# A change to a kernel

A Trainium2 kernel in raw Bass. Each change is traced through the code before it is run; then its result is given, and at the end why.

## The inputs

The reference program's inputs, by name, type and shape:

~~~text
x: float32 [32, 64, 256]
ctx_2048: float32 [32, 64, 256]
mask_1xSxS2_ff0: float32 [1, 64, 64]
L0_attn_Wq: float32 [256, 256]
L0_attn_Wk: float32 [256, 128]
L0_attn_Wv: float32 [256, 128]
L0_attn_Wo: float32 [256, 256]
L0_attn_lam_q1: float32 [8]
L0_attn_lam_k1: float32 [8]
L0_attn_lam_q2: float32 [8]
L0_attn_lam_k2: float32 [8]
L0_attn_g: float32 [16]
L0_xattn_W: float32 [64, 64]
L0_ffn_select_weight: float32 [8, 256, 8]
L0_ffn_select_mean_diff: float32 [8, 256]
L0_ffn_imp_center: float32 [8]
L0_ffn_imp_slope: float32 [8]
L0_ffn_lora_update: float32 [8, 256, 8]
L0_ffn_lora_degen: float32 [8, 256, 8]
L0_ffn_bias_w: float32 [8, 256]
L0_ffn_debias_w: float32 [8, 256]
L1_attn_A_log: float32 [32]
L1_attn_D: float32 [32]
L1_attn_B_w: float32 [64, 256]
L1_attn_B_b: float32 [64]
L1_attn_C_w: float32 [64, 256]
L1_attn_C_b: float32 [64]
L1_attn_dt_w: float32 [32, 256]
L1_attn_dt_b: float32 [32]
L1_attn_out_w: float32 [256, 256]
L1_attn_out_b: float32 [256]
L1_xattn_Wq: float32 [256, 2048]
L1_xattn_bq: float32 [2048]
L1_xattn_Wk: float32 [256, 512]
L1_xattn_bk: float32 [512]
L1_xattn_Wv: float32 [256, 512]
L1_xattn_bv: float32 [512]
L1_xattn_Wo: float32 [2048, 256]
L1_xattn_qn_w: float32 [128]
L1_xattn_kn_w: float32 [128]
L1_ffn_Wg: float32 [8, 256, 256]
L1_ffn_Wu: float32 [8, 256, 256]
L1_ffn_Wd: float32 [8, 256, 256]
L1_ffn_Ga: float32 [2, 256, 64]
L1_ffn_Gb: float32 [2, 64, 256]
L1_ffn_Ua: float32 [2, 256, 64]
L1_ffn_Ub: float32 [2, 64, 256]
L1_ffn_Da: float32 [2, 256, 64]
L1_ffn_Db: float32 [2, 64, 256]
L1_ffn_Wr: float32 [256, 8]
L1_ffn_temperature: float32 [1]
~~~

## The kernel

This version passes the check below. Parts that the changes do not touch are left out, as marked.

~~~python
import math
from contextlib import ExitStack
import numpy as np
import concourse.bass as bass
from concourse import mybir
F32 = mybir.dt.float32
BF16 = mybir.dt.bfloat16
ALU = mybir.AluOpType
ACT = mybir.ActivationFunctionType
AX = mybir.AxisListType
P = 128
BATCH, SEQ, E = 32, 64, 256
TILES = BATCH * SEQ // P
PAIRS = TILES // 2
KC = E // P
LN_EPS = 1e-5
FLT_MAX = 3.4028235e38
MASKED = -1.0e30
EXP_LN = "natural_log_exp_and_others"
class Core:
    def __init__(self, nc, ctx, dram):
        self.nc, self.ctx, self.dram = nc, ctx, dram
        self.psum = ctx.enter_context(nc.psum_tensor("psum", [P, 8, 512], F32))
        self.x = self.sb("x", [P, TILES, E])
        self.context = self.sb("context", [P, TILES, E])
        self.row_stats = self.sb("row_stats", [P, TILES, 6])
        self.ident = self.sb("ident", [P, P])
        self.context_loaded = ctx.enter_context(nc.semaphore("context_loaded"))
        self.semaphores = []
    def sb(self, name, shape, dtype=F32):
        return self.ctx.enter_context(self.nc.sbuf_tensor(name, shape, dtype))
    def sem(self, name):
        self.semaphores.append(self.nc.alloc_semaphore(name=name))
        return self.semaphores[-1]
# ... lines 35 to 38 left out
    def sems(self, name, count):
        return [self.sem(f"{name}{j}") for j in range(count)]
def chunked(weight):
    return weight.rearrange("(c p) o -> p c o", p=P)
class RowNorm:
    def __init__(self, core, stage, scope):
        nc = core.nc
        sb = lambda name, shape: scope.enter_context(nc.sbuf_tensor(f"{stage}_{name}", shape, F32))
        self.core = core
        self.sum2, self.half = sb("sum2", [P, TILES]), sb("half", [P, TILES])
        self.spread, self.mean = sb("spread", [P, TILES]), sb("mean", [P, TILES])
# ... lines 50 to 56 left out
    def on_vector(self, dve):
# ... lines 58 to 66 left out
        nc.vector.scalar_tensor_tensor(self.var[:], self.spread[:], 1.0 / E, self.half[:], ALU.mult, ALU.add).then_inc(self.var_ready, 1)
    def on_scalar(self, act):
        nc = self.core.nc
        act.wait_ge(self.var_ready, 1)
        nc.scalar.activation(self.log_var[:], self.var[:], ACT.Ln, bias=self.eps[:]).then_inc(self.log_ready, 1)
        act.wait_ge(self.log_ready, 1)
        nc.scalar.activation(self.rstd[:], self.log_var[:], ACT.Exp, scale=-0.5).then_inc(self.ready, 1)
    def normalise(self, out, t):
        return self.core.nc.vector.tensor_scalar(
            out, self.core.x[:, t, :], self.mean[:, bass.ts(t, 1)], self.rstd[:, bass.ts(t, 1)],
            ALU.subtract, ALU.mult)
def load_inputs(core):
# ... lines 79 to 81 left out
    x_loaded = core.sems("x_loaded", parts)
    ident_loaded = core.sem("ident_loaded")
    stats_done = core.sem("first_stats_done")
    with nc.Block() as block:
        @block.sync
        def _(sp):
# ... lines 88 to 90 left out
            sp.dma_start(core.ident[:], dram["ident"]).then_inc(ident_loaded, 16)
            sp.dma_start(core.context[:], dram["ctx"].rearrange("(t p) e -> p t e", p=P)).then_inc(core.context_loaded, 16)
            sp.wait_ge(ident_loaded, 16)
            sp.wait_ge(stats_done, TILES)
        @block.vector
        def _(dve):
            for g in range(parts):
                dve.wait_ge(x_loaded[g], 16)
                for t in range(g * per, (g + 1) * per):
                    nc.vector.bn_stats(core.row_stats[:, t, :], core.x[:, t, :]).then_inc(stats_done, 1)
# ... lines 101 to 106 left out
            sp.dma_start(core.dram["out"].rearrange("(t p) e -> p t e", p=P), core.x[:]).then_inc(stored, 16)
            sp.wait_ge(stored, 16)
D_HEADS, D_KV_HEADS, D_HD = 16, 8, 8
D_DV = 2 * D_HD
LAMBDA_INIT = 0.8 - 0.6 * math.exp(-0.3 * 12)
RMS_EPS = 1e-6
def differential_attention(core):
    nc, dram, ps, ident = core.nc, core.dram, core.psum, core.ident
    with ExitStack() as scope:
        sb = lambda name, shape, dt=F32: scope.enter_context(nc.sbuf_tensor(f"da_{name}", shape, dt))
        sem = lambda name: core.sem(f"da_{name}")
        ln = RowNorm(core, "da", scope)
        w_qk = sb("w_qk", [P, KC, 6 * P])
        w_v = sb("w_v", [P, KC, P])
        w_o = sb("w_o", [P, KC, E])
        gain = sb("gain", [P, 1])
        rotary = sb("rotary", [P, 2, 3 * P])
        head_mask = sb("head_mask", [P, D_HEADS])
        causal = sb("causal", [P, 8 * SEQ], BF16)
        ident_bf = sb("ident_bf", [P, P], BF16)
# ... lines 127 to 160 stand in the diff
                             (head_mask[:], dram["da_head_mask"]), (causal[:], dram["causal"]), (ident_bf[:], dram["ident_bf"]),
                             (lam_in[:], dram["da_lam"]), (w_o[:], chunked(dram["da_w_o"])), (gain[:], dram["da_gain"]),
                             ):
                sp.dma_start(out, src).then_inc(loaded, 16)
            sp.wait_ge(loaded, LOADS)
        @block.gpsimd
        def _(pool):
# ... lines 168 to 221 stand in the diff
            nc.vector.memset(rms_eps[:], RMS_EPS)
            dve.wait_ge(loaded, LOADS)
            nc.vector.tensor_tensor(lam_prod[:], lam_in[:, 0:2], lam_in[:, 2:4], ALU.mult).then_inc(lam_steps, 1)
            dve.wait_ge(lam_steps, 1)
            nc.vector.tensor_reduce(lam_dot[:], lam_prod[:], AX.X, ALU.add).then_inc(lam_dots, 1)
            for c in range(KC):
                nc.vector.tensor_scalar(w_o[:, c], w_o[:, c], gain[:], 1.0 - LAMBDA_INIT, ALU.mult, ALU.mult).then_inc(wo_scaled, 1)
            dve.wait_ge(lam_exps, 1)
            nc.vector.tensor_tensor(lam[:], lam_exp[:, 0:1], lam_exp[:, 1:2], ALU.subtract).then_inc(lam_steps, 1)
            dve.wait_ge(lam_steps, 2)
# ... lines 232 to 368 stand in the diff
MAX_ROW = 96
STACK_ROWS = MAX_ROW + PARTS
RING = 3
V_COLS = 32
SELU_SCALE, SELU_ALPHA = 1.0507009873554805, 1.6732632423543772
def split_parts(core):
    nc, dram = core.nc, core.dram
    with ExitStack() as scope:
        sb = lambda name, shape, dt=F32: scope.enter_context(nc.sbuf_tensor(f"sp_{name}", shape, dt))
        sem = lambda name: core.sem(f"sp_{name}")
        ln = RowNorm(core, "sp", scope)
        rows = sb("rows", [P, 2, E])
        rest = sb("rest", [P, 2, 2, E])
        parts = sb("parts", [P, 2, 2, PARTS, E], BF16)
        rows_ready, high_ready, rest_ready, mid_ready, low_ready = (
            sem("rows_ready"), sem("high_ready"), sem("rest_ready"), sem("mid_ready"), sem("low_ready"))
        stored = core.sems("sp_stored", 2)
        scaled_ready = sem("scaled_ready")
        STORES = 2 * PARTS * 16
        block = scope.enter_context(nc.Block())
        def source(kind, u, t):
            return rows[:, u, :] if kind == 0 else core.context[:, t, :]
        @block.vector
        def _(dve):
            ln.on_vector(dve)
            dve.wait_ge(ln.ready, 1)
            nc.vector.tensor_scalar(ln.rstd[:], ln.rstd[:], C_HD ** -0.5, None, ALU.mult).then_inc(scaled_ready, 1)
            dve.wait_ge(scaled_ready, 1)
            with dve.Fori(0, PAIRS) as i:
                for u in range(2):
                    dve.wait_ge(low_ready, 2 * (2 * i + u) + 1)
                    ln.normalise(rows[:, u], 2 * i + u).then_inc(rows_ready, 1)
        @block.scalar
        def _(act):
            ln.on_scalar(act)
            act.wait_ge(core.context_loaded, 16)
            with act.Fori(0, PAIRS) as i:
                for u in range(2):
# ... lines 407 to 409 left out
                    for kind in range(2):
                        nc.scalar.copy(parts[:, u, kind, 0], source(kind, u, t)).then_inc(high_ready, 1)
                    for kind in range(2):
                        act.wait_ge(rest_ready, 2 * t + (kind + 1))
                        nc.scalar.copy(parts[:, u, kind, 1], rest[:, u, kind]).then_inc(mid_ready, 1)
        @block.gpsimd
        def _(pool):
            pool.sem_inc(low_ready, 2 * 2 - 1)
            with pool.Fori(0, PAIRS) as i:
                for u in range(2):
                    t = 2 * i + u
                    for kind in range(2):
                        pool.wait_ge(high_ready, 2 * t + (kind + 1))
                        nc.gpsimd.tensor_tensor(rest[:, u, kind], source(kind, u, t), parts[:, u, kind, 0], ALU.subtract).then_inc(rest_ready, 1)
                    for kind in range(2):
                        pool.wait_ge(mid_ready, 2 * t + (kind + 1))
                        pool.wait_ge(rest_ready, 2 * t + (kind + 1))
                        nc.gpsimd.tensor_tensor(parts[:, u, kind, 2], rest[:, u, kind], parts[:, u, kind, 1], ALU.subtract).then_inc(low_ready, 1)
# ... lines 428 to 441 left out
def feature_attention(core):
    nc, dram, ps, ident = core.nc, core.dram, core.psum, core.ident
    split_parts(core)
    with ExitStack() as scope:
        sb = lambda name, shape, dt=F32: scope.enter_context(nc.sbuf_tensor(f"fa_{name}", shape, dt))
        sem = lambda name: core.sem(f"fa_{name}")
        ident_bf = sb("ident_bf", [P, P], BF16)
# ... lines 449 to 451 left out
        values = sb("values", [P, RING, 2, 2 * C_HEADS, V_COLS])
# ... lines 453 to 457 left out
        probs = sb("probs", [P, 4, 2, 2, E])
        mixedT = sb("mixedT", [P, 2, E])
        inv = sb("inv", [P, 2 * C_HEADS])
# ... lines 461 to 466 left out
        values_psum, values_ready = sem("values_psum"), sem("values_ready")
# ... lines 468 to 470 left out
        scored, exp_done, mixed_done, mixedT_ready = sem("scored"), sem("exp_done"), sem("mixed_done"), sem("mixedT_ready")
        mixed_rows, inv_ready, mixed_ready = sem("mixed_rows"), sem("inv_ready"), sem("mixed_ready")
        mixed_turned, mixed_c_ready, projected = sem("mixed_turned"), sem("mixed_c_ready"), sem("projected")
        below_ready, above_ready, exp_below_ready, selu_ready = sem("below_ready"), sem("above_ready"), sem("exp_below_ready"), sem("selu_ready")
        x_ready, stats_done = sem("x_ready"), sem("stats_done")
# ... lines 476 to 519 left out
        def _(dve):
# ... lines 521 to 523 left out
            def maxima(t, b):
                for h in range(C_HEADS):
                    dve.wait_ge(max_scored, 16 * t + (8 * b + h + 1))
                    nc.vector.tensor_reduce(neg_max[:, b, :, h], ps[:, h % 2, :].rearrange("p (q k) -> p q k", q=2),
                                            AX.X, ALU.max, negate=True).then_inc(max_taken, 1)
                dve.wait_ge(max_taken, 16 * t + (8 * b + 8))
                k = 2 * t + (b + 1)
                nc.vector.tensor_copy(max_parts[:, b, :, 0], neg_max[:, b]).then_inc(max_high, 1)
                dve.wait_ge(max_high, k)
                nc.vector.tensor_tensor(max_rest[:, b], neg_max[:, b], max_parts[:, b, :, 0], ALU.subtract).then_inc(max_left, 1)
                dve.wait_ge(max_left, k)
                nc.vector.tensor_copy(max_parts[:, b, :, 1], max_rest[:, b]).then_inc(max_mid, 1)
                dve.wait_ge(max_mid, k)
                nc.vector.tensor_tensor(max_parts[:, b, :, 2], max_rest[:, b], max_parts[:, b, :, 1], ALU.subtract).then_inc(max_split, 1)
# ... lines 538 to 571 left out
        def _(act):
# ... lines 573 to 580 left out
            def exponentials(t, b, g):
                act.wait_ge(scored, 8 * t + (4 * b + g + 1))
                act.wait_ge(mixed_done, 4 * t + (2 * b + g // 2 + 1))
                nc.scalar.activation(probs[:, g].rearrange("p h k q -> p h (k q)"), ps[:, 2 + 2 * (g % 2):4 + 2 * (g % 2), :], ACT.Exp).then_inc(exp_done, 1)
# ... lines 585 to 619 left out
        def _(pe):
# ... lines 621 to 650 left out
            def score(t, slot, b, g):
                pe.wait_ge(exp_done, 8 * t + (4 * b + g + 1))
                for h in range(2):
                    for k in range(2):
                        done = nc.tensor.matmul(ps[:, 2 + 2 * (g % 2) + h, k * E:(k + 1) * E],
                                                k_stack[0:STACK_ROWS, slot, b, 2 * g + h, k * P:(k + 1) * P],
                                                q_stack[0:STACK_ROWS, slot, b, 2 * g + h, :], start=True, stop=True)
                done.then_inc(scored, 1)
# ... lines 659 to 712 left out
F_N, F_S, F_H = 8, 8, 8
F_SEL, F_UPD = F_N * F_S, F_N * F_H
F_IN = F_SEL + F_N + F_UPD
F_MEAN, F_UPD_AT = F_SEL, F_SEL + F_N
F_ROWS = 96
WIDE = 4
EXP_LIMIT = 87.0
def selected_update(core):
    nc, dram, ps, ident = core.nc, core.dram, core.psum, core.ident
    with ExitStack() as scope:
        sb = lambda name, shape, dt=F32: scope.enter_context(nc.sbuf_tensor(f"ff_{name}", shape, dt))
        sem = lambda name: core.sem(f"ff_{name}")
        ln = RowNorm(core, "ff", scope)
# ... lines 726 to 728 left out
        center, slope, first = sb("center", [P, F_N]), sb("slope", [P, F_N]), sb("first", [P, F_N])
        ones = sb("ones", [P, P])
        shift_parts, shift = sb("shift_parts", [P, KC, F_IN]), sb("shift", [P, F_IN])
        xn, xT = sb("xn", [P, WIDE, E]), sb("xT", [P, WIDE, E])
        proj = sb("proj", [P, TILES, F_IN])
        squares = sb("squares", [P, TILES, F_SEL])
# ... lines 735 to 740 left out
        xn_ready, xT_psum, xT_ready, projected, proj_ready = (sem(n) for n in ("xn_ready", "xT_psum", "xT_ready", "projected", "proj_ready"))
        squares_ready, gate_step, z_ready, gate_exp, hot_ready = (sem(n) for n in ("squares_ready", "gate_step", "z_ready", "gate_exp", "hot_ready"))
        chosen_ready, bias_ready, turned, chosenT_ready, moved_ready, back, x_ready, stats_done = (
# ... lines 744 to 893 left out
S_HD = E // S_HEADS
LEVELS = SEQ.bit_length() - 1
def state_space(core):
    nc, dram, ps, ident = core.nc, core.dram, core.psum, core.ident
    with ExitStack() as scope:
        sb = lambda name, shape, dt=F32: scope.enter_context(nc.sbuf_tensor(f"ss_{name}", shape, dt))
        sem = lambda name: core.sem(f"ss_{name}")
        ln = RowNorm(core, "ss", scope)
# ... lines 902 to 907 left out
        xn, xT = sb("xn", [P, 2, E]), sb("xT", [P, 2, E])
# ... lines 909 to 911 left out
        same, same_dot = sb("same", [P, TILES, P]), sb("same_dot", [P, TILES])
# ... lines 913 to 919 left out
        xn_ready, xT_psum, xT_ready, projected, bc_ready, dt_raw, scored, scores_ready = (
            sem(n) for n in ("xn_ready", "xT_psum", "xT_ready", "projected", "bc_ready", "dt_raw", "scored", "scores_ready"))
        soft_step, tail_exp, tail_log, rate_ready, dA_ready, spans_psum, decay_ready, own_step = (
            sem(n) for n in ("soft_step", "tail_exp", "tail_log", "rate_ready", "dA_ready", "spans_psum", "decay_ready", "own_step"))
        pool_step, inputs_ready, own_ready, biased, level_ready, level_psum, outputs_ready, y_psum, yT_ready, out_psum, x_ready, stats_done = (
            sem(n) for n in ("pool_step", "inputs_ready", "own_ready", "biased", "level_ready", "level_psum", "outputs_ready",
                             "y_psum", "yT_ready", "out_psum", "x_ready", "stats_done"))
        LOADS = 10 * 16
        by_head = lambda a: a.rearrange("p (h d) -> p h d", d=S_HD)
# ... lines 929 to 1084 left out
G_HEADS, G_KV, G_HD = 16, 4, 128
G_GROUP = G_HEADS // G_KV
Q_COLS, KV_COLS = G_HEADS * G_HD, G_KV * G_HD
G_CHUNK = Q_COLS // G_KV
def grouped_attention(core):
    nc, dram, ps, ident = core.nc, core.dram, core.psum, core.ident
    with ExitStack() as scope:
        sb = lambda name, shape, dt=F32: scope.enter_context(nc.sbuf_tensor(f"ga_{name}", shape, dt))
        sem = lambda name: core.sem(f"ga_{name}")
        ln = RowNorm(core, "ga", scope)
        w_q, w_k, w_v = sb("w_q", [P, KC, Q_COLS]), sb("w_k", [P, KC, KV_COLS]), sb("w_v", [P, KC, KV_COLS])
        w_o = sb("w_o", [P, G_HEADS, E])
# ... lines 1097 to 1099 left out
        ones, rms_eps = sb("ones", [P, P]), sb("rms_eps", [P, 1])
        xn, xT, ctxT = sb("xn", [P, E]), sb("xT", [P, E]), sb("ctxT", [P, KC, P])
        q, squares = sb("q", [P, Q_COLS]), sb("squares", [P, Q_COLS])
# ... lines 1103 to 1106 left out
        values = sb("values", [P, 2, KV_COLS])
        scoresT = sb("scoresT", [P, G_HEADS * SEQ])
        probs = sb("probs", [P, G_HEADS, SEQ])
        top, total, inv = sb("top", [P, G_HEADS]), sb("total", [P, G_HEADS]), sb("inv", [P, G_HEADS])
        probsT = sb("probsT", [P, G_HEADS * SEQ])
        mixedT = sb("mixedT", [P, G_HEADS, P])
        loaded, consts_set, zeroed, ctx_ready = sem("loaded"), sem("consts_set"), sem("zeroed"), sem("ctx_ready")
        xn_ready, xT_psum, xT_ready, q_psum, q_ready, squares_ready, q_sums, q_logs, q_invs, diag_ready, qT_psum, qT_ready = (
            sem(n) for n in ("xn_ready", "xT_psum", "xT_ready", "q_psum", "q_ready", "squares_ready", "q_sums", "q_logs", "q_invs",
                             "diag_ready", "qT_psum", "qT_ready"))
        k_psum, k_ready, k_squared, k_sums, k_logs, k_invs, kT_ready, v_psum, v_ready = (
            sem(n) for n in ("k_psum", "k_ready", "k_squared", "k_sums", "k_logs", "k_invs", "kT_ready", "v_psum", "v_ready"))
        scored, scoresT_ready, turned, masked, top_ready, shifted, exp_done, totals, inv_ready, probs_ready = (
            sem(n) for n in ("scored", "scoresT_ready", "turned", "masked", "top_ready", "shifted", "exp_done", "totals", "inv_ready", "probs_ready"))
        probsT_psum, probsT_ready, mixed_psum, mixed_ready, out_psum, x_ready, stats_done = (
            sem(n) for n in ("probsT_psum", "probsT_ready", "mixed_psum", "mixed_ready", "out_psum", "x_ready", "stats_done"))
        LOADS = 11 * 16
        block = scope.enter_context(nc.Block())
        def pipeline(eng, project, step):
            project(0)
            with eng.Fori(0, TILES - 1) as t:
                step(t, True)
            step(TILES - 1, False)
# ... lines 1130 to 1408 left out
M_EXPERTS, M_FF = 8, 256
# ... lines 1410 to 1414 left out
    nc, dram, ps, ident = core.nc, core.dram, core.psum, core.ident
    with ExitStack() as scope:
        sb = lambda name, shape, dt=F32: scope.enter_context(nc.sbuf_tensor(f"mo_{name}", shape, dt))
        sem = lambda name: core.sem(f"mo_{name}")
        ln = RowNorm(core, "mo", scope)
        weights = [sb(name, [P, M_EXPERTS, KC, M_FF]) for name in ("w_gate", "w_up", "w_down")]
# ... lines 1421 to 1424 left out
        temperature, first = sb("temperature", [P, 1]), sb("first", [P, M_EXPERTS])
        xn, xT_now, xT = sb("xn", [P, 2, E]), sb("xT_now", [P, 2, E]), sb("xT", [P, KC, TILES * P])
# ... lines 1427 to 1430 left out
        loaded, folded_psum, folded, xn_ready, xT_psum, xT_ready, xT_kept, routed, logits_ready, route_step, inverted = (
            sem(n) for n in ("loaded", "folded_psum", "folded", "xn_ready", "xT_psum", "xT_ready", "xT_kept", "routed", "logits_ready", "route_step", "inverted"))
# ... lines 1433 to 1655 left out
def decoder(nc, dram, stages=None):
    with ExitStack() as ctx:
        for name in ("q_parts", "k_parts"):
            dram[name] = nc.dram_tensor(name, (STACK, BATCH * C_HEADS, E), BF16, kind="Internal").ap()
        core = Core(nc, ctx, dram)
# ... lines 1661 to 1666 left out
        if stages is not None and 6 not in stages:
# ... lines 1668 to 1673 left out
    scale = np.float32(D_HD ** -0.5)
    return np.stack([np.concatenate([t * scale, t * scale, t], axis=1) for t in (cos, sin)], axis=1).astype(np.float32)
def swapped(w):
    rows = w.shape[0]
# ... lines 1678 to 1684 left out
    rows = np.arange(P)
# ... lines 1686 to 1697 left out
        "causal": np.tile(tri, (2, 8)),
# ... lines 1699 to 1704 left out
    spread = lambda v: np.broadcast_to(v[None], (P, v.shape[0]))
# ... lines 1706 to 1720 left out
        half = 1 << level
# ... lines 1722 to 1740 left out
def kernel(**inputs):
# ... lines 1742 to 1745 left out
    dram = {n: nc.dram_tensor(f"in_{n}", v.shape, mybir.dt.from_np(v.dtype), kind="ExternalInput").ap() for n, v in arrays.items()}
    dram["out"] = nc.dram_tensor("out", (BATCH * SEQ, E), F32, kind="ExternalOutput").ap()
# ... lines 1748 to 1750 left out
~~~

## The check

Each version is built for the chip and then run in the instruction-level simulator with its race detector on. The run must end, and the outputs must be finite and agree with the reference within bounds. A version can fail by a data race, a semaphore race, a deadlock, NaN or inf, wrong values, a read of memory that it has not written, or a refusal by the build. The simulator fills memory that was never written with NaN and refuses most reads of bytes that still belong to an earlier tile.

## Change 1, to the kernel above

~~~diff
--- before.py
+++ after.py
@@ -127,34 +127,43 @@
         lam_in = sb("lam_in", [P, 4, D_HD])
         lam_prod, lam_dot, lam_exp, lam = sb("lam_prod", [P, 2, D_HD]), sb("lam_dot", [P, 2]), sb("lam_exp", [P, 2]), sb("lam", [P, 1])
         rms_eps = sb("rms_eps", [P, 1])
-        xn = sb("xn", [P, 2, E])
-        xT = sb("xT", [P, 2, E])
-        rot_a, rot_b, rot = sb("rot_a", [P, 2, 3 * P]), sb("rot_b", [P, 2, 3 * P]), sb("rot", [P, 2, 3 * P])
-        keys = sb("keys", [P, 2, D_HEADS, P])
-        values = sb("values", [P, 2, 2, D_KV_HEADS, 64])
-        top = sb("top", [P, 2, 2, D_HEADS])
-        probs = sb("probs", [P, 2, 2, D_HEADS * SEQ])
-        probsT = sb("probsT", [P, 2, 2, D_HEADS * SEQ])
-        headsT = sb("headsT", [P, 2, 1024])
-        inv = sb("inv", [P, 2, 2, D_HEADS])
-        part0, part1 = sb("part0", [P, 2, E]), sb("part1", [P, 2, E])
-        attn, squares, scaled = sb("attn", [P, 2, E]), sb("squares", [P, 2, E]), sb("scaled", [P, 2, E])
-        square_sum, rms_log, rms_inv = sb("square_sum", [P, 2, D_HEADS]), sb("rms_log", [P, 2, D_HEADS]), sb("rms_inv", [P, 2, D_HEADS])
-        attnT = sb("attnT", [P, 2, E])
+        xn, xT = sb("xn", [P, E]), sb("xT", [P, E])
+        rot_a, rot_b, rot = sb("rot_a", [P, 3 * P]), sb("rot_b", [P, 3 * P]), sb("rot", [P, 3 * P])
+        keys = sb("keys", [P, D_HEADS, P])
+        kept = sb("kept", [P, TILES, 2, P])
+        values = sb("values", [P, 2, D_KV_HEADS, 64])
+        top = sb("top", [P, 2, D_HEADS])
+        probs = sb("probs", [P, 2, D_HEADS * SEQ])
+        probsT = sb("probsT", [P, 2, D_HEADS * SEQ])
+        headsT = sb("headsT", [P, 1024])
+        inv = sb("inv", [P, 2, D_HEADS])
+        part0, part1 = sb("part0", [P, E]), sb("part1", [P, E])
+        attn, squares, scaled = sb("attn", [P, E]), sb("squares", [P, E]), sb("scaled", [P, E])
+        square_sum, rms_log, rms_inv = sb("square_sum", [P, D_HEADS]), sb("rms_log", [P, D_HEADS]), sb("rms_inv", [P, D_HEADS])
+        attnT = sb("attnT", [P, E])
         loaded = sem("loaded")
-        consts_set, lam_ready, lam_dots, lam_exps, wo_scaled = sem("consts_set"), sem("lam_ready"), sem("lam_dots"), sem("lam_exps"), sem("wo_scaled")
-        lam_steps = sem("lam_steps")
-        xn_ready, xT_psum, xT_ready = sem("xn_ready"), sem("xT_psum"), sem("xT_ready")
-        projected, rot_parts, rot_ready, values_ready, keys_ready = sem("projected"), sem("rot_parts"), sem("rot_ready"), sem("values_ready"), sem("keys_ready")
-        scored, top_raw, top_ready = core.sems("da_scored", 2), sem("top_raw"), sem("top_ready")
-        shifted, exp_done = core.sems("da_shifted", 2), core.sems("da_exp_done", 2)
-        probsT_psum, probsT_ready = core.sems("da_probsT_psum", 2), core.sems("da_probsT_ready", 2)
-        heads_psum, headsT_ready, heads_rows = sem("heads_psum"), sem("headsT_ready"), sem("heads_rows")
-        inv_ready, inv_lam, parts_ready, attn_ready, squares_ready, square_sums = sem("inv_ready"), sem("inv_lam"), sem("parts_ready"), sem("attn_ready"), sem("squares_ready"), sem("square_sums")
-        rms_logs, rms_ready, scaled_ready = sem("rms_logs"), sem("rms_ready"), sem("scaled_ready")
-        attnT_psum, attnT_ready, out_psum, x_ready, stats_done = sem("attnT_psum"), sem("attnT_ready"), sem("out_psum"), sem("x_ready"), sem("stats_done")
+        consts_set, lam_ready, lam_dots, lam_exps, wo_scaled, lam_steps = (
+            sem(n) for n in ("consts_set", "lam_ready", "lam_dots", "lam_exps", "wo_scaled", "lam_steps"))
+        xn_ready, xT_psum, xT_ready, projected, v_kept, rot_parts, rot_ready, values_ready, keys_ready = (
+            sem(n) for n in ("xn_ready", "xT_psum", "xT_ready", "projected", "v_kept", "rot_parts", "rot_ready", "values_ready", "keys_ready"))
+        scored, top_raw, top_ready, shifted, exp_done, probsT_psum, probsT_ready = (
+            core.sems("da_" + n, 2) for n in ("scored", "top_raw", "top_ready", "shifted", "exp_done", "probsT_psum", "probsT_ready"))
+        heads_psum, headsT_ready, heads_rows, inv_ready, inv_lam, parts_ready, attn_ready, squares_ready, square_sums = (
+            sem(n) for n in ("heads_psum", "headsT_ready", "heads_rows", "inv_ready", "inv_lam", "parts_ready", "attn_ready", "squares_ready", "square_sums"))
+        rms_logs, rms_ready, scaled_ready, attnT_psum, attnT_ready, out_psum, x_ready, stats_done = (
+            sem(n) for n in ("rms_logs", "rms_ready", "scaled_ready", "attnT_psum", "attnT_ready", "out_psum", "x_ready", "stats_done"))
         LOADS = 9 * 16
         block = scope.enter_context(nc.Block())
+        def pipeline(eng, turn):
+            first, last = 1, TILES - 3
+            for t in range(-3, first):
+                turn(t, lambda k: 0 <= k < TILES)
+            with eng.Fori(first, last) as t:
+                turn(t, lambda k: True)
+            for t in range(last, TILES + 1):
+                turn(t, lambda k: 0 <= k < TILES)
+        def started(t, first):
+            return not isinstance(t, int) or t >= first
         @block.sync
         def _(sp):
             for out, src in ((w_qk[:], chunked(dram["da_w_qk"])), (w_v[:], chunked(dram["da_w_v"])), (rotary[:], dram["rotary"]),
@@ -168,54 +177,75 @@
             nc.gpsimd.memset(values[:], 0.0).then_inc(consts_set, 1)
             pool.wait_ge(consts_set, 1)
             for half in range(2):
-                ones = values[64 * half:64 * half + 64, :, :, :, half * 17 + D_DV:half * 17 + D_DV + 1]
+                ones = values[64 * half:64 * half + 64, :, :, half * 17 + D_DV:half * 17 + D_DV + 1]
                 nc.gpsimd.memset(ones, 1.0).then_inc(consts_set, 1)
-            with pool.Fori(0, PAIRS) as i:
-                for u in range(2):
-                    n = pool.snap(2 * i + (u + 1))
-                    pool.wait_ge(rot_ready, n)
+            pool.wait_ge(consts_set, 3)
+            def turn(t, valid):
+                if valid(t):
+                    pool.wait_ge(v_kept, t + 1)
+                    if started(t, 1):
+                        pool.wait_ge(heads_psum, 2 * t)
+                    if started(t, -1) and valid(t + 1):
+                        pool.wait_ge(keys_ready, t + 2)
+                    for half in range(2):
+                        rows = slice(64 * half, 64 * half + 64)
+                        done = nc.gpsimd.tensor_copy(values[rows, :, :, half * 17:half * 17 + D_DV],
+                                                     kept[rows, t].rearrange("p b (h d) -> p b h d", d=D_DV))
+                    done.then_inc(values_ready, 1)
+                if valid(t + 2):
+                    pool.wait_ge(rot_ready, t + 3)
+                    if valid(t):
+                        pool.wait_ge(values_ready, t + 1)
                     nc.gpsimd.tensor_tensor(
-                        keys[:, u], rot[:, u, None, 2 * P:3 * P].to_broadcast([P, D_HEADS, P]),
+                        keys[:], rot[:, None, 2 * P:3 * P].to_broadcast([P, D_HEADS, P]),
                         head_mask[:, :, None].to_broadcast([P, D_HEADS, P]), ALU.mult).then_inc(keys_ready, 1)
+            pipeline(pool, turn)
         @block.scalar
         def _(act):
             act.preload_act_table_set(EXP_LN)
             ln.on_scalar(act)
             act.wait_ge(lam_dots, 1)
             nc.scalar.activation(lam_exp[:], lam_dot[:], ACT.Exp).then_inc(lam_exps, 1)
-            act.wait_ge(consts_set, 3)
-            with act.Fori(0, PAIRS) as i:
-                ns = [act.snap(2 * i + (u + 1)) for u in range(2)]
-                for u, n in enumerate(ns):
-                    act.wait_ge(xT_psum, n)
-                    nc.scalar.copy(xT[:, u], ps[:, 6 + u, 0:E]).then_inc(xT_ready, 1)
-                for u, n in enumerate(ns):
-                    act.wait_ge(projected, n)
+            def turn(t, valid):
+                if valid(t + 2):
+                    act.wait_ge(projected, t + 3)
                     for b in range(2):
                         for half in range(2):
-                            copied = nc.scalar.copy(
-                                values[64 * half:64 * half + 64, u, b, :, half * 17:half * 17 + D_DV],
-                                ps[64 * b:64 * b + 64, 6 + u, E:E + P].rearrange("p (h d) -> p h d", d=D_DV))
-                    copied.then_inc(values_ready, 1)
-                for u, n in enumerate(ns):
-                    for r in range(2):
-                        act.wait_ge(shifted[r], n)
-                        nc.scalar.activation(probs[:, u, r], probs[:, u, r], ACT.Exp).then_inc(exp_done[r], 1)
-                for u, n in enumerate(ns):
-                    for r in range(2):
-                        act.wait_ge(probsT_psum[r], n)
-                        nc.scalar.copy(probsT[:, u, r].rearrange("p (b c) -> p b c", b=2), ps[:, 6:8, :]).then_inc(probsT_ready[r], 1)
-                for u, n in enumerate(ns):
-                    act.wait_ge(heads_psum, n)
-                    nc.scalar.copy(headsT[:, u].rearrange("p (b c) -> p b c", b=2), ps[:, 0:2, :]).then_inc(headsT_ready, 1)
-                for u, n in enumerate(ns):
-                    act.wait_ge(square_sums, n)
-                    nc.scalar.activation(rms_log[:, u], square_sum[:, u], ACT.Ln, bias=rms_eps[:], scale=1.0 / D_DV).then_inc(rms_logs, 1)
-                    act.wait_ge(rms_logs, n)
-                    nc.scalar.activation(rms_inv[:, u], rms_log[:, u], ACT.Exp, scale=-0.5).then_inc(rms_ready, 1)
-                for u, n in enumerate(ns):
-                    act.wait_ge(attnT_psum, n)
-                    nc.scalar.copy(attnT[:, u], ps[:, 6 + u, 0:E]).then_inc(attnT_ready, 1)
+                            done = nc.scalar.copy(kept[64 * half:64 * half + 64, t + 2, b, :], ps[64 * b:64 * b + 64, 4, 3 * P:4 * P])
+                    done.then_inc(v_kept, 1)
+                if valid(t - 1):
+                    act.wait_ge(attn_ready, t)
+                    nc.scalar.activation(squares[:], attn[:], ACT.Square).then_inc(squares_ready, 1)
+                def take_probsT(r):
+                    for c in range(2):
+                        act.wait_ge(probsT_psum[r], 2 * t + (c + 1))
+                        nc.scalar.copy(probsT[:, r, c * 512:(c + 1) * 512], ps[:, 6 + c, :]).then_inc(probsT_ready[r], 1)
+                def exponentials(r):
+                    act.wait_ge(shifted[r], t + 2)
+                    nc.scalar.activation(probs[:, r], probs[:, r], ACT.Exp).then_inc(exp_done[r], 1)
+                if valid(t):
+                    take_probsT(0)
+                if valid(t + 1):
+                    exponentials(0)
+                if valid(t - 1):
+                    act.wait_ge(square_sums, t)
+                    nc.scalar.activation(rms_log[:], square_sum[:], ACT.Ln, bias=rms_eps[:], scale=1.0 / D_DV).then_inc(rms_logs, 1)
+                    act.wait_ge(rms_logs, t)
+                    nc.scalar.activation(rms_inv[:], rms_log[:], ACT.Exp, scale=-0.5).then_inc(rms_ready, 1)
+                if valid(t):
+                    take_probsT(1)
+                    for c in range(2):
+                        act.wait_ge(heads_psum, 2 * t + (c + 1))
+                        nc.scalar.copy(headsT[:, c * 512:(c + 1) * 512], ps[:, c, :]).then_inc(headsT_ready, 1)
+                if valid(t - 1):
+                    act.wait_ge(attnT_psum, t)
+                    nc.scalar.copy(attnT[:], ps[:, 2, 0:E]).then_inc(attnT_ready, 1)
+                if valid(t + 3):
+                    act.wait_ge(xT_psum, t + 4)
+                    nc.scalar.copy(xT[:], ps[:, 3, 0:E]).then_inc(xT_ready, 1)
+                if valid(t + 1):
+                    exponentials(1)
+            pipeline(act, turn)
         @block.vector
         def _(dve):
             ln.on_vector(dve)
@@ -232,137 +262,167 @@
             nc.vector.tensor_scalar(lam[:], lam[:], LAMBDA_INIT, None, ALU.add).then_inc(lam_ready, 1)
             dve.wait_ge(lam_ready, 1)
             dve.wait_ge(ln.ready, 1)
-            with dve.Fori(0, PAIRS) as i:
-                ns = [dve.snap(2 * i + (u + 1)) for u in range(2)]
-                for u, n in enumerate(ns):
-                    ln.normalise(xn[:, u], 2 * i + u).then_inc(xn_ready, 1)
-                for u, n in enumerate(ns):
-                    dve.wait_ge(projected, n)
-                    nc.vector.tensor_tensor(rot_a[:, u], ps[:, 0, 0:3 * P], rotary[:, 0], ALU.mult)
-                    nc.vector.tensor_tensor(rot_b[:, u], ps[:, 1, 0:3 * P], rotary[:, 1], ALU.mult).then_inc(rot_parts, 1)
-                    dve.wait_ge(rot_parts, n)
-                    nc.vector.tensor_tensor(rot[:, u], rot_a[:, u], rot_b[:, u], ALU.add).then_inc(rot_ready, 1)
-                for u, n in enumerate(ns):
-                    score = [ps[:, 2 + 2 * r:4 + 2 * r, :].rearrange("p b (h s) -> p (b h) s", s=SEQ) for r in range(2)]
+            dve.sem_inc(x_ready, 1)
+            by_head = lambda a: a.rearrange("p (h d) -> p h d", d=D_DV)
+            scores = [ps[:, 2 + 2 * r:4 + 2 * r, :].rearrange("p b (h s) -> p (b h) s", s=SEQ) for r in range(2)]
+            heads = ps[:, 6:8, :].rearrange("p r (g c) -> p r g c", c=64)
+            sums = [heads[:, r, :, 0:34].rearrange("p g (h d) -> p g h d", d=17)[:, :, :, D_DV] for r in range(2)]
+            weighted = [heads[:, r, :, 0:34].rearrange("p g (h d) -> p g h d", d=17)[:, :, :, 0:D_DV] for r in range(2)]
+            pair = lambda a: a.rearrange("p (g h) -> p g h", h=2)
+            quad = lambda a: a.rearrange("p (g h d) -> p g h d", h=2, d=D_DV)
+            spread = lambda a: pair(a)[:, :, :, None].to_broadcast([P, D_HEADS // 2, 2, D_DV])
+            def turn(t, valid):
+                def maxima(r):
+                    dve.wait_ge(scored[r], t + 2)
+                    nc.vector.tensor_reduce(top[:, r], scores[r], AX.X, ALU.max).then_inc(top_raw[r], 1)
+                def shift(r):
+                    dve.wait_ge(top_raw[r], t + 2)
+                    nc.vector.tensor_scalar(top[:, r], top[:, r], FLT_MAX, -FLT_MAX, ALU.min, ALU.max).then_inc(top_ready[r], 1)
+                    dve.wait_ge(top_ready[r], t + 2)
+                    if started(t, 0):
+                        dve.wait_ge(probsT_psum[r], 2 * t + 2)
+                    nc.vector.scalar_tensor_tensor(
+                        probs[:, r].rearrange("p (h s) -> p h s", s=SEQ), scores[r], FLT_MAX,
+                        top[:, r, :, None].to_broadcast([P, D_HEADS, SEQ]), ALU.min, ALU.subtract).then_inc(shifted[r], 1)
+                if valid(t + 2):
+                    dve.wait_ge(projected, t + 3)
+                    nc.vector.tensor_tensor(rot_b[:], ps[:, 5, 0:3 * P], rotary[:, 1], ALU.mult)
+                    dve.wait_ge(v_kept, t + 3)
+                    nc.vector.tensor_tensor(rot_a[:], ps[:, 4, 0:3 * P], rotary[:, 0], ALU.mult).then_inc(rot_parts, 1)
+                if valid(t + 1):
+                    maxima(0)
+                    shift(0)
+                if valid(t - 1):
+                    dve.wait_ge(squares_ready, t)
+                    nc.vector.tensor_reduce(square_sum[:], by_head(squares[:]), AX.X, ALU.add).then_inc(square_sums, 1)
+                if valid(t + 1):
+                    maxima(1)
+                if valid(t + 2):
+                    dve.wait_ge(rot_parts, t + 3)
+                    nc.vector.tensor_tensor(rot[:], rot_a[:], rot_b[:], ALU.add).then_inc(rot_ready, 1)
+                if valid(t + 1):
+                    shift(1)
+                if valid(t - 1):
+                    dve.wait_ge(rms_ready, t)
+                    nc.vector.tensor_tensor(by_head(scaled[:]), by_head(attn[:]), rms_inv[:, :, None].to_broadcast([P, D_HEADS, D_DV]),
+                                            ALU.mult).then_inc(scaled_ready, 1)
+                if valid(t + 3):
+                    ln.normalise(xn[:], t + 3).then_inc(xn_ready, 1)
+                if valid(t):
+                    dve.wait_ge(heads_rows, t + 1)
                     for r in range(2):
-                        dve.wait_ge(scored[r], n)
-                        nc.vector.tensor_reduce(top[:, u, r], score[r], AX.X, ALU.max).then_inc(top_raw, 1)
-                    dve.wait_ge(top_raw, 2 * n)
-                    nc.vector.tensor_scalar(top[:, u], top[:, u], FLT_MAX, -FLT_MAX, ALU.min, ALU.max).then_inc(top_ready, 1)
-                    dve.wait_ge(top_ready, n)
-                    for r in range(2):
-                        nc.vector.scalar_tensor_tensor(
-                            probs[:, u, r].rearrange("p (h s) -> p h s", s=SEQ), score[r], FLT_MAX,
-                            top[:, u, r, :, None].to_broadcast([P, D_HEADS, SEQ]), ALU.min, ALU.subtract).then_inc(shifted[r], 1)
-                for u, n in enumerate(ns):
-                    dve.wait_ge(heads_rows, n)
-                    heads = ps[:, 2:4, :].rearrange("p r (g c) -> p r g c", c=64)
-                    sums = [heads[:, r, :, 0:34].rearrange("p g (h d) -> p g h d", d=17)[:, :, :, D_DV] for r in range(2)]
-                    weighted = [heads[:, r, :, 0:34].rearrange("p g (h d) -> p g h d", d=17)[:, :, :, 0:D_DV] for r in range(2)]
-                    pair = lambda a: a.rearrange("p (g h) -> p g h", h=2)
-                    quad = lambda a: a.rearrange("p (g h d) -> p g h d", h=2, d=D_DV)
-                    spread = lambda a: pair(a)[:, :, :, None].to_broadcast([P, D_HEADS // 2, 2, D_DV])
-                    for r in range(2):
-                        nc.vector.reciprocal(pair(inv[:, u, r]), sums[r]).then_inc(inv_ready, 1)
-                    dve.wait_ge(inv_ready, 2 * n)
-                    nc.vector.tensor_scalar(inv[:, u, 1], inv[:, u, 1], lam[:], None, ALU.mult).then_inc(inv_lam, 1)
-                    nc.vector.tensor_tensor(quad(part0[:, u]), weighted[0], spread(inv[:, u, 0]), ALU.mult)
-                    dve.wait_ge(inv_lam, n)
-                    nc.vector.tensor_tensor(quad(part1[:, u]), weighted[1], spread(inv[:, u, 1]), ALU.mult).then_inc(parts_ready, 1)
-                    dve.wait_ge(parts_ready, n)
-                    nc.vector.tensor_tensor(attn[:, u], part0[:, u], part1[:, u], ALU.subtract).then_inc(attn_ready, 1)
-                    dve.wait_ge(attn_ready, n)
-                    nc.vector.tensor_tensor(squares[:, u], attn[:, u], attn[:, u], ALU.mult).then_inc(squares_ready, 1)
-                    dve.wait_ge(squares_ready, n)
-                    nc.vector.tensor_reduce(square_sum[:, u], squares[:, u].rearrange("p (h d) -> p h d", d=D_DV), AX.X, ALU.add).then_inc(square_sums, 1)
-                for u, n in enumerate(ns):
-                    dve.wait_ge(rms_ready, n)
-                    nc.vector.tensor_tensor(
-                        scaled[:, u].rearrange("p (h d) -> p h d", d=D_DV), attn[:, u].rearrange("p (h d) -> p h d", d=D_DV),
-                        rms_inv[:, u, :, None].to_broadcast([P, D_HEADS, D_DV]), ALU.mult).then_inc(scaled_ready, 1)
-                for u, n in enumerate(ns):
-                    dve.wait_ge(out_psum, n)
-                    nc.vector.tensor_tensor(core.x[:, 2 * i + u, :], core.x[:, 2 * i + u, :], ps[:, 4 + u, 0:E], ALU.add).then_inc(x_ready, 1)
-                    dve.wait_ge(x_ready, n)
-                    nc.vector.bn_stats(core.row_stats[:, 2 * i + u, :], core.x[:, 2 * i + u, :]).then_inc(stats_done, 1)
+                        nc.vector.reciprocal(pair(inv[:, r]), sums[r]).then_inc(inv_ready, 1)
+                    dve.wait_ge(inv_ready, 2 * t + 2)
+                    nc.vector.tensor_scalar(inv[:, 1], inv[:, 1], lam[:], None, ALU.mult).then_inc(inv_lam, 1)
+                    nc.vector.tensor_tensor(quad(part0[:]), weighted[0], spread(inv[:, 0]), ALU.mult)
+                    dve.wait_ge(inv_lam, t + 1)
+                    nc.vector.tensor_tensor(quad(part1[:]), weighted[1], spread(inv[:, 1]), ALU.mult).then_inc(parts_ready, 1)
+                    dve.wait_ge(parts_ready, t + 1)
+                    nc.vector.tensor_tensor(attn[:], part0[:], part1[:], ALU.subtract).then_inc(attn_ready, 1)
+                if valid(t - 1):
+                    dve.wait_ge(out_psum, t)
+                    nc.vector.tensor_tensor(core.x[:, t - 1, :], core.x[:, t - 1, :], ps[:, 2, E:2 * E], ALU.add).then_inc(x_ready, 1)
+                    dve.wait_ge(x_ready, t + 1)
+                    nc.vector.bn_stats(core.row_stats[:, t - 1, :], core.x[:, t - 1, :]).then_inc(stats_done, 1)
+            pipeline(dve, turn)
             dve.wait_ge(stats_done, TILES)
         @block.tensor
         def _(pe):
             pe.wait_ge(loaded, LOADS)
             pe.wait_ge(wo_scaled, KC)
-            with pe.Fori(0, PAIRS) as i:
-                ns = [pe.snap(2 * i + (u + 1)) for u in range(2)]
-                for u, n in enumerate(ns):
-                    pe.wait_ge(xn_ready, n)
+            def turn(t, valid):
+                def score(r):
+                    for half in range(2):
+                        bank = 2 + 2 * r + half
+                        nc.tensor.matmul(ps[:, bank, :], ident_bf[:], causal[:], start=True, stop=False, skip_group_check=True)
+                        for b in range(2):
+                            done = nc.tensor.matmul(
+                                ps[64 * b:64 * b + 64, bank, :], rot[:, r * P + 64 * b:r * P + 64 * b + 64],
+                                keys[:, 8 * half:8 * half + 8, 64 * b:64 * b + 64], start=False, stop=(b == 1), skip_group_check=True)
+                    done.then_inc(scored[r], 1)
+                def turn_probs(r):
+                    pe.wait_ge(exp_done[r], t + 1)
+                    for c in range(2):
+                        if r == 1:
+                            pe.wait_ge(probsT_ready[0], 2 * t + (c + 1))
+                        for j in range(4):
+                            done = nc.tensor.transpose(ps[:, 6 + c, j * P:(j + 1) * P], probs[:, r, (4 * c + j) * P:(4 * c + j + 1) * P], ident[:])
+                        done.then_inc(probsT_psum[r], 1)
+                if valid(t + 1):
+                    pe.wait_ge(keys_ready, t + 2)
+                    if started(t, 0):
+                        pe.wait_ge(shifted[0], t + 1)
+                    if started(t, 1):
+                        pe.wait_ge(x_ready, t)
+                    score(0)
+                if valid(t):
+                    if started(t, 1):
+                        pe.wait_ge(parts_ready, t)
+                    turn_probs(0)
+                if valid(t + 1):
+                    if started(t, 0):
+                        pe.wait_ge(shifted[1], t + 1)
+                    if valid(t + 2):
+                        pe.wait_ge(rot_parts, t + 3)
+                    score(1)
+                if valid(t):
+                    turn_probs(1)
+                    pe.wait_ge(values_ready, t + 1)
+                    for c in range(2):
+                        pe.wait_ge(probsT_ready[1], 2 * t + (c + 1))
+                        if started(t, 1):
+                            pe.wait_ge(headsT_ready, 2 * t - 1 + c)
+                        for b in range(2):
+                            for j in range(4 * c, 4 * c + 4):
+                                weights = probsT[:].rearrange("p r (j t) -> p r j t", t=P)[:, :, j, 64 * b:64 * b + 64]
+                                out = ps[64 * (j % 2):64 * (j % 2) + 64, c, :].rearrange("p (g r b t) -> p g r b t", g=2, r=2, b=2)[:, (j // 2) % 2, :, b, :]
+                                done = nc.tensor.matmul(out, values[:, b, j, :], weights, start=True, stop=True)
+                        done.then_inc(heads_psum, 1)
+                if valid(t - 1):
+                    pe.wait_ge(scaled_ready, t)
+                    if valid(t + 1):
+                        pe.wait_ge(shifted[0], t + 2)
+                    else:
+                        pe.wait_ge(x_ready, t)
                     for c in range(KC):
-                        done = nc.tensor.transpose(ps[:, 6 + u, c * P:(c + 1) * P], xn[:, u, c * P:(c + 1) * P], ident[:])
+                        done = nc.tensor.transpose(ps[:, 2, c * P:(c + 1) * P], scaled[:, c * P:(c + 1) * P], ident[:])
+                    done.then_inc(attnT_psum, 1)
+                if valid(t + 3):
+                    pe.wait_ge(xn_ready, t + 4)
+                    if valid(t + 1):
+                        pe.wait_ge(shifted[0], t + 2)
+                    for c in range(KC):
+                        done = nc.tensor.transpose(ps[:, 3, c * P:(c + 1) * P], xn[:, c * P:(c + 1) * P], ident[:])
                     done.then_inc(xT_psum, 1)
-                for u, n in enumerate(ns):
-                    pe.wait_ge(xT_ready, n)
-                    if u == 1:
-                        pe.wait_ge(rot_ready, ns[0])
+                if valid(t):
+                    for c in range(2):
+                        pe.wait_ge(headsT_ready, 2 * t + (c + 1))
+                        for r in range(2):
+                            for g in range(2 * c, 2 * c + 2):
+                                done = nc.tensor.transpose(ps[:, 6 + r, g * P:(g + 1) * P],
+                                                           headsT[:].rearrange("p (g r t) -> p g r t", g=4, r=2)[:, g, r, :], ident[:])
+                    done.then_inc(heads_rows, 1)
+                if valid(t - 1):
+                    pe.wait_ge(attnT_ready, t)
+                    for c in range(KC):
+                        done = nc.tensor.matmul(ps[:, 2, E:2 * E], attnT[:, c * P:(c + 1) * P], w_o[:, c],
+                                                start=(c == 0), stop=(c == KC - 1))
+                    done.then_inc(out_psum, 1)
+                if valid(t + 3):
+                    pe.wait_ge(xT_ready, t + 4)
+                    if valid(t + 1):
+                        pe.wait_ge(shifted[1], t + 2)
+                    elif valid(t + 2):
+                        pe.wait_ge(rot_parts, t + 3)
                     for m in range(6):
                         for c in range(KC):
-                            nc.tensor.matmul(ps[:, m // 3, (m % 3) * P:(m % 3 + 1) * P], w_qk[:, c, m * P:(m + 1) * P],
-                                             xT[:, u, c * P:(c + 1) * P], start=(c == 0), stop=(c == KC - 1))
+                            nc.tensor.matmul(ps[:, 4 + m // 3, (m % 3) * P:(m % 3 + 1) * P], w_qk[:, c, m * P:(m + 1) * P],
+                                             xT[:, c * P:(c + 1) * P], start=(c == 0), stop=(c == KC - 1))
                     for c in range(KC):
-                        done = nc.tensor.matmul(ps[:, 6 + u, E:E + P], xT[:, u, c * P:(c + 1) * P], w_v[:, c],
+                        done = nc.tensor.matmul(ps[:, 4, 3 * P:4 * P], xT[:, c * P:(c + 1) * P], w_v[:, c],
                                                 start=(c == 0), stop=(c == KC - 1))
                     done.then_inc(projected, 1)
-                for u, n in enumerate(ns):
-                    pe.wait_ge(keys_ready, n)
-                    for r in range(2):
-                        if u == 1:
-                            pe.wait_ge(shifted[r], ns[0])
-                        for half in range(2):
-                            nc.tensor.matmul(ps[:, 2 + 2 * r + half, :], ident_bf[:], causal[:], start=True, stop=False, skip_group_check=True)
-                            for b in range(2):
-                                done = nc.tensor.matmul(
-                                    ps[64 * b:64 * b + 64, 2 + 2 * r + half, :], rot[:, u, r * P + 64 * b:r * P + 64 * b + 64],
-                                    keys[:, u, 8 * half:8 * half + 8, 64 * b:64 * b + 64], start=False, stop=(b == 1), skip_group_check=True)
-                        done.then_inc(scored[r], 1)
-                for u, n in enumerate(ns):
-                    for r in range(2):
-                        pe.wait_ge(exp_done[r], n)
-                        if (u, r) == (0, 0):
-                            pe.wait_ge(values_ready, ns[1])
-                        else:
-                            pe.wait_ge(probsT_ready[1 - r], ns[0] if (u, r) != (1, 1) else ns[1])
-                        for j in range(D_KV_HEADS):
-                            done = nc.tensor.transpose(ps[:, 6 + j // 4, (j % 4) * P:(j % 4 + 1) * P], probs[:, u, r, j * P:(j + 1) * P], ident[:])
-                        done.then_inc(probsT_psum[r], 1)
-                    pe.wait_ge(probsT_ready[0], n)
-                    pe.wait_ge(probsT_ready[1], n)
-                    if u == 0:
-                        pe.wait_ge(rot_ready, ns[1])
-                    else:
-                        pe.wait_ge(headsT_ready, ns[0])
-                    for b in range(2):
-                        for j in range(D_KV_HEADS):
-                            weights = probsT[:, u].rearrange("p r (j t) -> p r j t", t=P)[:, :, j, 64 * b:64 * b + 64]
-                            out = ps[64 * (j % 2):64 * (j % 2) + 64, 0:2, :].rearrange("p k (g r b t) -> p (k g) r b t", g=2, r=2, b=2)[:, j // 2, :, b, :]
-                            done = nc.tensor.matmul(out, values[:, u, b, j, :], weights, start=True, stop=True)
-                    done.then_inc(heads_psum, 1)
-                for u, n in enumerate(ns):
-                    pe.wait_ge(headsT_ready, n)
-                    if u == 1:
-                        pe.wait_ge(parts_ready, ns[0])
-                    for r in range(2):
-                        for g in range(4):
-                            done = nc.tensor.transpose(ps[:, 2 + r, g * P:(g + 1) * P],
-                                                       headsT[:, u].rearrange("p (g r t) -> p g r t", g=4, r=2)[:, g, r, :], ident[:])
-                    done.then_inc(heads_rows, 1)
-                for u, n in enumerate(ns):
-                    pe.wait_ge(scaled_ready, n)
-                    for c in range(KC):
-                        done = nc.tensor.transpose(ps[:, 6 + u, c * P:(c + 1) * P], scaled[:, u, c * P:(c + 1) * P], ident[:])
-                    done.then_inc(attnT_psum, 1)
-                for u, n in enumerate(ns):
-                    pe.wait_ge(attnT_ready, n)
-                    for c in range(KC):
-                        done = nc.tensor.matmul(ps[:, 4 + u, 0:E], attnT[:, u, c * P:(c + 1) * P], w_o[:, c],
-                                                start=(c == 0), stop=(c == KC - 1))
-                    done.then_inc(out_psum, 1)
+            pipeline(pe, turn)
 C_HEADS, C_HD = 8, 8
 PARTS = 3
 STACK = PARTS * C_HD
~~~

### Trace

1. Hunks in order.
- Buffers: xn, xT, rot*, keys, values, probs, probsT and the rest lose their two-deep axis. `kept` [P, 16, 2, 128] is new. `top_raw` and `top_ready` become pairs; `v_kept` is new. `pipeline` runs turns -3..0, a loop over 1..12, then 13..16.
- Pool: `values` is copied from `kept`; keys are built two tiles ahead.
- Scalar: V goes to `kept`; `squares` moves here; probsT and headsT are copied in halves.
- Vector: turn order is rewritten; `x_ready` is pre-incremented.
- Tensor: projection in banks 4/5, score r in 2+2r and 3+2r, xT in 3, attnT and out in 2, probsT and rows in 6/7, heads in 0/1.

2. Indices. In the loop t is 1..12, so `t - 1` is 0..11 and `t + 3` is 4..15; every `valid` is truly in range. Turn -3 projects tile 0; turn 16 stores tile 15. Each stage covers tiles 0..15 once. Closed.

3. Space. `kept` adds 16 KiB per partition, but halving probs and probsT (8 KiB saved each), keys (8 KiB) and headsT (4 KiB) already exceeds that. Closed.

4. Banks 4/5: can score(1) overwrite a projection still being read? In turn 5, projection 7 was written in turn 4. Scalar reads V from bank 4 while Vector reads bank 5 for rot_b; Vector then does `dve.wait_ge(v_kept, t + 3)` before reading bank 4, so the two readers never share a bank. rot_a increments `rot_parts`, and PE waits `rot_parts` >= 8 before score(1) of tile 6. The next projection (tile 8) waits `shifted[1]` >= 7, tile 6's last read. At turn -2 `valid(-1)` fails and the `elif` waits `rot_parts` >= 1, tile 0. At turn -1 the wait is `shifted[1]` >= 1. At turn 14 no projection is outstanding, and `shifted[1]` >= 15 covers the previous score. Closed.

5. Banks 2/3. score(0) in turn t waits `shifted[0]` >= t+1 and `x_ready` >= t. With the initial increment, tile k leaves `x_ready` at k+2, so t means tile t-2, whose output sat in bank 2 in turn t-1. attnT and xT wait `shifted[0]` >= t+2. At turns 15 and 16 the `else` asks `x_ready` >= 15 and 16, tiles 13 and 14. Scalar's reads of banks 2 and 3 are covered by `attnT_ready` and `xT_ready`, waited before the PE moves on. Closed.

6. Banks 6/7. turn_probs(0) waits `parts_ready` >= t, the last Vector read of tile t-1's rows. For r=1 each half waits `probsT_ready[0]` >= 2t+c+1. The row transposes come after both waits on `probsT_ready[1]`, made in the heads loop. Banks 0/1: `headsT_ready` >= 2t-1+c is exactly chunk c of tile t-1. The new output view picks bank c = j//4 and g = (j//2)%2, the old (k g) = j//2 split up. Closed.

7. Accumulation flags. V now shares bank 4 with three Q/K groups, and a start clears bits over the whole bank, as the Trainium skill's PSUM page says. Each group finishes both of its c matmuls before the next start, so no open sum is cut. The out matmul in bank 2 starts after attnT has been copied away. Closed.

8. Single rot and keys. `rot` for tile t+2 is written after maxima(1), which waited `scored[1]` >= t+2; PE has then finished with tile t+1's rot and keys, and Pool had finished reading that rot before `keys_ready`. Pool writes the new keys after `rot_ready` >= t+3. rot_b at turn -1 overwrites an operand of tile 0's add: `projected` >= 2 descends from xn_ready 2, issued behind that add on the same Vector queue. Closed.

9. Pool. The padding memsets are waited with `consts_set` 3. `values` for tile t waits `heads_psum` >= 2t, both heads chunks of tile t-1. Do the two half copies under one increment leave the first uncovered? They write partitions 0..63 and 64..127, so neither depends on the other. The Trainium skill's GPSIMD page says an instruction completes when all eight cores are done, idle ones sending a dummy request, and a core takes the next instruction only after its share of the previous one. So the second copy's completion covers the first. Pool reads SBUF `kept`, no PSUM; each tile has its own `kept` slot, so nothing overwrites it. head_mask's load is ordered through `rot_ready`, since Vector waited `loaded`. Closed, though it rests on that rule.

10. xn: `projected` >= t+3 precedes writing tile t+3, so the transpose of tile t+2 is done. xT: Scalar waited the same count. probs[r]: shift waits `probsT_psum[r]` >= 2t+2, both halves of tile t. probsT and headsT: the next `probsT_psum` and `heads_psum` come behind the old readers on PE, whose matmuls complete in order. attn: the new write follows `squares_ready` t, and the scaled product through Vector's own wait on `inv_ready` >= 2t+2, issued behind it. squares: `attn_ready` t is issued behind the previous reduction. square_sum: `rms_ready` t-1 was waited. rms_inv: `square_sums` t is issued behind the old scaled product. scaled: `out_psum` t-1 was waited. attnT: `attnT_psum` t sits behind the old out matmul. All close.

11. Deadlock, middle turn 5.
- PE score(0) needs keys 6, from Pool's turn 4. turn_probs(0) needs exponentials from Scalar's turn 4.
- Scalar takes probsT(0); Vector shifts score 6 and reduces squares of tile 4, freeing Scalar for exp(0) and the logs.
- score(1) needs rot_parts 8, issued first in Vector's turn. turn_probs(1) needs probsT(0). Vector's shift(1) needs turn_probs(1), ahead of any PE wait on that shift.
- scaled and xn follow; PE's attnT and xT then run, Scalar having copied headsT. Rows need `headsT_ready`, projection needs `shifted[1]`; Vector's parts need rows.
No cycle. Turn -3 starts from xn 1; turn 16 needs scaled, attnT and out of tile 15. Closed.

12. Semaphores. `dve.sem_inc(x_ready, 1)` precedes every Vector increment of it in program order, and PE's first wait, `x_ready` >= 1 at turn 1, asks only for it. Each other semaphore has one incrementing engine. Tops now wait `top_raw[r]` and `top_ready[r]` at t+2, one increment per tile each. Closed.

13. Values. Square runs on Scalar; if the preloaded set lacked it, the skill says a back-end pass inserts a load. It is listed with the cheap functions found in every set. The math is otherwise unchanged. Closed.

14. Forecast: a pass. The riskiest access is score(1) over banks 4/5 shared with the projection, closed by `pe.wait_ge(rot_parts, t + 3)` behind `dve.wait_ge(v_kept, t + 3)`. Residual doubt lies in Pool's paired copies under one increment.

Verdict before the run: it passes the check (chance of passing: 85 in 100).

### Result

The version passed the check.

## Why change 1 passed

A near version failed with a data race:

~~~text
RaceCondition: Serialization hazard (Pool instruction with Q7 core 4 reading SBUF partitions 64-79 then Pool instruction with Q7 core 0 reading SBUF partitions 64-79): the earlier instruction is Pool instruction #10 and engine Pool is only synchronized with Pool instructions through #9 when the current instruction issues; two Q7 cores both reading, or both writing, the same 16 SBUF partitions at the same time can corrupt data and hang the Pool engine (seen on trn2 hardware). Make the Pool engine wait for the earlier instruction's completion before it issues the current one.
Earlier instruction:
[cut]
~~~

From that version to this one:

~~~diff
--- before.py
+++ after.py
@@ -186,4 +186,6 @@
                     if started(t, 1):
                         pool.wait_ge(heads_psum, 2 * t)
+                    if started(t, -1) and valid(t + 1):
+                        pool.wait_ge(keys_ready, t + 2)
                     for half in range(2):
                         rows = slice(64 * half, 64 * half + 64)
@@ -193,4 +195,6 @@
                 if valid(t + 2):
                     pool.wait_ge(rot_ready, t + 3)
+                    if valid(t):
+                        pool.wait_ge(values_ready, t + 1)
                     nc.gpsimd.tensor_tensor(
                         keys[:], rot[:, None, 2 * P:3 * P].to_broadcast([P, D_HEADS, P]),
~~~

The easiest place to break is Pool's alternation between a 128-partition multiply and copies that start at partition 64. The multiply's core 4 reads partitions 64-79; the `half == 1` copy has `rows` 64 to 127, so there core 0 reads them. Nothing in issue order holds core 0 until core 4 is done. The rule comes from the message: two Q7 cores reading the same 16 partitions must be kept apart, here by a wait on the earlier instruction's completion.

`pool.wait_ge(keys_ready, t + 2)` gives that before the copies: in turn 5 it asks for 7, the multiply of tile 6 issued in turn 4. At turn 0 it asks for 2, tile 1's multiply; turn 14's 16 covers the last one. `pool.wait_ge(values_ready, t + 1)` does the reverse before the next multiply.

The near version lacked both. Its message has core 4 first and core 0 second. In this block only the multiply has core 4 reading partitions 64-79 and only the `half == 1` copy has core 0 reading them, so the pair is the keys multiply followed by that copy, the case the first wait closes. A version lacking only the second wait was not run. The two copies touch disjoint partitions, 0 to 63 and 64 to 127, and need no wait between them.

On a chip. No chip run of this version is shown, and a pass in the simulator leaves that open.

The trace in hindsight. The forecast was right. Step 9 decided Pool's part but tested only the memset wait, PSUM access, slot reuse, the load of `head_mask` and whether the second copy's completion covers the first. It never set the copies beside the keys multiply, and neither `keys_ready` on Pool nor Pool's `values_ready` wait appears in the trace, so the closest risk went unclosed. Step 14 named banks 4/5 as riskiest and left its doubt on the paired copies; the near run shows the danger lay between multiply and copy. The pass settles that doubt for the simulator only. Step 11 left Pool's two added waits out of its deadlock walk; both ask for instructions already issued on Pool, so they add no cycle. Step 13 leaned on a load inserted by the back end. Its remark that Square is listed with the functions found in every set goes beyond the skill, which names relu, copy, identity and abs there and lists square in the 1-ULP row.

To carry over. When a change adds GPSIMD instructions whose operands start at different partitions, work out for each pair, adjacent or not, which Q7 core touches each 16 partitions, and find the completion wait or explicit drain wherever two different cores both read, or both write, there.
